# A change to a kernel

A Trainium2 kernel in raw Bass. Each change is traced through the code before it is run; then its result is given, and at the end why.

## The inputs

From the reference program:

~~~python
kernel_name = 'mk_conv_seq_d4_conv_nhwc384_r4_5c7c70'
~~~

The reference program's inputs, by name, type and shape:

~~~text
x: float32 [8, 16, 16, 96]
L0_conv_w1: float32 [16, 9, 8, 12, 12, 2]
L0_conv_b1: float32 [16, 9, 8, 12, 2]
L0_conv_norm1_w: float32 [96]
L0_conv_norm1_b: float32 [96]
L0_conv_norm2_w: float32 [96]
L0_conv_norm2_b: float32 [96]
L0_conv_mlp_w1: float32 [96, 384]
L0_conv_mlp_b1: float32 [384]
L0_conv_mlp_w2: float32 [384, 96]
L0_conv_mlp_b2: float32 [96]
L1_conv_Wu: float32 [96, 192]
L1_conv_bu: float32 [192]
L1_conv_Wv: float32 [96, 192]
L1_conv_bv: float32 [192]
L1_conv_Wo: float32 [192, 96]
L1_conv_bo: float32 [96]
L1_conv_r1_pw: float32 [1, 128]
L1_conv_r1_pb: float32 [128]
L1_conv_r1_lw: float32 [3, 128, 128]
L1_conv_r1_lb: float32 [3, 128]
L1_conv_r1_ow: float32 [128, 192]
L1_conv_r1_ob: float32 [192]
L1_conv_r2_pw: float32 [1, 128]
L1_conv_r2_pb: float32 [128]
L1_conv_r2_lw: float32 [3, 128, 128]
L1_conv_r2_lb: float32 [3, 128]
L1_conv_r2_ow: float32 [128, 192]
L1_conv_r2_ob: float32 [192]
L2_conv_ln_g: float32 [96]
L2_conv_ln_b: float32 [96]
L2_conv_w_in: float32 [384, 96]
L2_conv_w_out: float32 [96, 192]
L2_conv_f_wih_fw: float32 [288, 192]
L2_conv_f_whh_fw: float32 [288, 96]
L2_conv_f_bih_fw: float32 [288]
L2_conv_f_bhh_fw: float32 [288]
L2_conv_f_wih_rv: float32 [288, 192]
L2_conv_f_whh_rv: float32 [288, 96]
L2_conv_f_bih_rv: float32 [288]
L2_conv_f_bhh_rv: float32 [288]
L2_conv_b_wih_fw: float32 [288, 192]
L2_conv_b_whh_fw: float32 [288, 96]
L2_conv_b_bih_fw: float32 [288]
L2_conv_b_bhh_fw: float32 [288]
L2_conv_b_wih_rv: float32 [288, 192]
L2_conv_b_whh_rv: float32 [288, 96]
L2_conv_b_bih_rv: float32 [288]
L2_conv_b_bhh_rv: float32 [288]
L3_conv_ln_g: float32 [96]
L3_conv_ln_b: float32 [96]
L3_conv_w_in: float32 [384, 96]
L3_conv_w_out: float32 [96, 192]
L3_conv_f_wih_fw: float32 [288, 192]
L3_conv_f_whh_fw: float32 [288, 96]
L3_conv_f_bih_fw: float32 [288]
L3_conv_f_bhh_fw: float32 [288]
L3_conv_f_wih_rv: float32 [288, 192]
L3_conv_f_whh_rv: float32 [288, 96]
L3_conv_f_bih_rv: float32 [288]
L3_conv_f_bhh_rv: float32 [288]
L3_conv_b_wih_fw: float32 [288, 192]
L3_conv_b_whh_fw: float32 [288, 96]
L3_conv_b_bih_fw: float32 [288]
L3_conv_b_bhh_fw: float32 [288]
L3_conv_b_wih_rv: float32 [288, 192]
L3_conv_b_whh_rv: float32 [288, 96]
L3_conv_b_bih_rv: float32 [288]
L3_conv_b_bhh_rv: float32 [288]
~~~

## The kernel

This version passes the check below. Parts that the changes do not touch are left out, as marked.

~~~python
from contextlib import ExitStack
import numpy as np
import concourse.bass as bass
from concourse import mybir
F32 = mybir.dt.float32
F16 = mybir.dt.float16
ALU = mybir.AluOpType
ACT = mybir.ActivationFunctionType
P = 128
BATCH, SIDE, C = 8, 16, 96
SEQ = SIDE * SIDE
TOKENS = BATCH * SEQ
TILES = TOKENS // P
X_PARTS = 2
HALVES = SEQ // P
BANK = 512
KW = SIDE // 2 + 1
FREQS = SIDE * KW
BLOCKS = 8
BLOCK = C // BLOCKS
QUARTERS = 4
FQ = FREQS // QUARTERS
STACKED = 64 + FQ
COMPLEX = 2 * BLOCK
HIDDEN = 4 * C
CHUNKS = 2
D1 = CHUNKS * C
LAGS = 2 * SIDE - 1
RPE = 128
DEPTH = 3
GRUS = ("f_%s_fw", "b_%s_rv", "f_%s_rv", "b_%s_fw")
GATES = 3
STEPS = 8
CHUNK_COUNT = SEQ // STEPS
GROUPS = 2
PER = 2 * BATCH
def flat(ap):
    return ap.rearrange("p a b -> p (a b)")
def split_tokens(ap):
    return ap.rearrange("p (b t) -> p b t", b=BATCH)
class Norm:
    def __init__(self, nc, ctx, name, stream, out, eps, stats, centred=True):
        sb = lambda n, shape: ctx.enter_context(nc.sbuf_tensor(f"{name}_{n}", shape, F32))
        sem = lambda n: ctx.enter_context(nc.semaphore(f"{name}_{n}"))
# ... lines 45 to 57 left out
def norm_vector(e, n):
    count = 0
    def link(ins):
        nonlocal count
        count += 1
        ins.then_inc(n.chained, 1)
        e.wait_ge(n.chained, count)
# ... lines 65 to 68 left out
    if n.centred:
        e.tensor_scalar(n.power[:], n.moments[:, :, 1], n.eps, None, ALU.add).then_inc(n.power_ready, 1)
    else:
        link(e.tensor_tensor(n.work[:], n.moments[:, :, 0], n.moments[:, :, 0], ALU.mult))
        e.scalar_tensor_tensor(out=n.power[:], in0=n.moments[:, :, 1], scalar=n.eps, in1=n.work[:],
                               op0=ALU.add, op1=ALU.add).then_inc(n.power_ready, 1)
    e.wait_ge(n.root_ready, 1)
    link(e.reciprocal(n.guess[:], n.root[:]))
# ... lines 77 to 87 left out
def early_stats(e, stats, rows, tiles, written, count):
    e.wait_ge(written, count)
    for i in tiles:
        last = e.bn_stats(stats[:, i, :], rows[:, i, :])
    return last
def norm_scalar(e, n):
    e.wait_ge(n.power_ready, 1)
    e.activation(n.warm[:], n.warm[:], ACT.Sqrt)
    e.wait_ge(n.power_ready, 2)
    e.activation(n.root[:], n.power[:], ACT.Sqrt).then_inc(n.root_ready, 1)
def transposes(e, n, ident, banks, turned):
    for i in range(TILES):
        e.wait_ge(n.rows_ready, i + 1)
        e.transpose(banks[i // 4][0:C, (i % 4) * P:(i % 4 + 1) * P], n.out[:, i, :], ident[:]).then_inc(turned, 1)
def fourier(nc, d, stream, ident, coef, loaded_x, ident_loaded, stats):
    with ExitStack() as ctx:
        rows, spatial, residual = (ctx.enter_context(nc.sbuf_tensor("l0_" + n, [P, TILES, C], F32))
                                   for n in ("rows", "spatial", "residual"))
        banks = [ctx.enter_context(nc.psum_tensor(f"l0_bank{i}", [P, BANK], F32)) for i in range(8)]
        mix_frequencies(nc, d, stream, ident, coef, loaded_x, ident_loaded, rows, spatial, residual, banks, stats)
        mlp(nc, d, stream, spatial, residual, rows, banks, ident, stats)
def mix_frequencies(nc, d, stream, ident, coef, loaded_x, ident_loaded, rows, spatial, residual, banks, stats):
    with ExitStack() as ctx:
        sb = lambda n, shape, dt=F32: ctx.enter_context(nc.sbuf_tensor("l0_" + n, shape, dt))
        sem = lambda n: ctx.enter_context(nc.semaphore("l0_" + n))
# ... lines 113 to 145 left out
        PRODUCT_BANKS = -(-FQ // 8)
        CUTS = (0, 8, 20, FQ)
        SPREADS = len(CUTS) - 1
        def share(buffer, part):
            dims = "n b" if buffer is spread else "b"
            return buffer[:].rearrange(f"p (j f) {dims} -> p j f {dims}", j=QUARTERS)[:, :, 2 * CUTS[part]:2 * CUTS[part + 1]]
        rpe = Coefficients(nc, ctx, coef, ident, banks[PRODUCT_BANKS:])
        with nc.Block() as block:
            @block.sync
            def _(e):
                e.dma_start(dft[:], d["dft"]).then_inc(loaded, 16)
                e.dma_start(mask[:], d["mask"]).then_inc(loaded, 16)
                e.dma_start(affine[:], d["L0_norm1"]).then_inc(loaded, 16)
                e.dma_start(w_raw[:], d["L0_w1"]).then_inc(w_loaded, 16)
                e.dma_start(bias[:], d["L0_b1"]).then_inc(w_loaded, 16)
                rpe.load(e, d)
                e.dma_start(idft[:], d["idft"]).then_inc(w_loaded, 16)
            @block.gpsimd
            def _(e):
                e.memset(by_freq[:], 0.0).then_inc(w_ready, 1)
                for w in w_for:
                    e.memset(w[:, :, COMPLEX:32], 0.0).then_inc(w_ready, 1)
                rpe.guesses(e)
            @block.vector
            def _(e):
# ... lines 171 to 176 left out
                e.wait_ge(loaded, 48)
                e.tensor_scalar(shift0[:], affine[:, 1:2], float(SIDE), None, ALU.mult).then_inc(chained, 1)
                e.wait_ge(evacuated, BATCH)
                e.wait_ge(chained, 1)
                e.tensor_scalar(spectrum[:, 0, :], spectrum[:, 0, :], shift0[:], None, ALU.add).then_inc(shifted, 1)
                e.wait_ge(shifted, 1)
                for part in range(SPREADS):
                    for n in range(0, BLOCKS, 2):
                        e.tensor_scalar(share(spread, part)[:, :, :, n, :], share(spectrum, part), mask[:, n:n + 1], None,
                                        ALU.mult).then_inc(spread_ready, 1)
                bias_v = bias[:].rearrange("p (f n) -> p f n", n=BLOCKS)
                for k in range(PRODUCT_BANKS):
# ... lines 189 to 193 left out
                    for f in range(f0, f1):
                        ins = e.tensor_tensor(
                            mixed[:, :, f].rearrange("p (n b) -> p n b", b=BATCH),
                            banks[k][:, (f - f0) * 64:(f - f0 + 1) * 64].rearrange("p (n b) -> p n b", b=BATCH),
                            bias_v[:, f, :].unsqueeze(2).to_broadcast([P, BLOCKS, BATCH]), ALU.add)
                    ins.then_inc(biased, 1)
                rpe.finish(e)
# ... lines 201 to 208 left out
                for g in range(4):
# ... lines 210 to 214 left out
                    early_stats(e, stats, spatial, [HALVES * b + half for b in range(4 * pair, 4 * pair + 4)], spatial_ready, g + 1)
                e.tensor_tensor(residual[:], spatial[:], stream[:], ALU.add).then_inc(residual_ready, 1)
                e.wait_ge(residual_ready, 1)
            @block.scalar
            def _(e):
# ... lines 220 to 223 left out
                e.activation(w_for[0][:, :, 0:COMPLEX], w_raw[:].rearrange("p (f m) -> p f m", m=COMPLEX),
                             ACT.Copy).then_inc(w_ready, 1)
                e.activation(pair[1][:, :, :, 1], raw[:, :, :, 0], ACT.Copy).then_inc(w_ready, 1)
                e.activation(pair[1][:, :, :, 0], raw[:, :, :, 1], ACT.Copy, scale=-1.0).then_inc(w_ready, 1)
                e.wait_ge(loaded, 48)
                for b in range(BATCH):
                    e.wait_ge(transformed, b + 1)
                    e.activation(spectrum[:, :, b], banks[b][0:C, 0:2 * FREQS], ACT.Copy, scale=affine[:, 0:1])\
                        .then_inc(evacuated, 1)
                e.wait_ge(shifted, 1)
                for part in range(SPREADS):
                    for n in range(1, BLOCKS, 2):
                        e.activation(share(spread, part)[:, :, :, n, :], share(spectrum, part), ACT.Copy, scale=mask[:, n:n + 1])\
                            .then_inc(spread_ready_s, 1)
                e.wait_ge(biased, PRODUCT_BANKS)
# ... lines 239 to 241 left out
                for m in range(1, 16, 2):
                    e.wait_ge(turned, m + 1)
                    n, b0 = m // 2, 4 * (m % 2)
                    for pair in range(2):
                        src = banks[m % 8][0:FQ, :].rearrange("p (b j m) -> p b j m", b=4, j=QUARTERS)
                        dst = by_freq[64 * pair:64 * pair + FQ, b0:b0 + 4, n, :].rearrange("p b (j m) -> p b j m", j=2)
                        src = src[:, :, 2 * pair:2 * pair + 2, 0:COMPLEX]
                        e.activation(dst, src, ACT.Copy).then_inc(turn_saved_s, 1)
            @block.tensor
            def _(e):
# ... lines 252 to 261 left out
                for f in range(FQ):
                    k, f8 = divmod(f, 8)
                    for part in range(SPREADS):
                        if f == CUTS[part]:
                            e.wait_ge(spread_ready, BLOCKS // 2 * (part + 1))
                            e.wait_ge(spread_ready_s, BLOCKS // 2 * (part + 1))
                    if f8 == 0 and k <= DEPTH:
                        rpe.layer(e, k)
                    if f8 == 5 and k <= DEPTH:
                        rpe.turn(e, k)
                    if f == FQ - 1:
                        rpe.output(e)
                    for part in range(2):
                        for j in range(QUARTERS):
                            freq = j * FQ + f
                            last = e.matmul(banks[k][32 * j:32 * j + 32, f8 * 64:(f8 + 1) * 64],
                                            w_for[part][:, freq, :], flat(spread[:, 2 * freq + part, :, :]),
                                            start=(part == 0), stop=(part == 1), skip_group_check=True)
                    if f8 == 7 or f == FQ - 1:
                        last.then_inc(products, 1)
                e.wait_ge(rpe.finished, 1)
                for m in range(16):
                    n, b0 = m // 2, 4 * (m % 2)
                    e.wait_ge(relu_done, n + 1)
                    if m >= 8:
                        e.wait_ge(turn_saved_v if m % 2 == 0 else turn_saved_s, 2 * ((m - 8) // 2 + 1))
                    for b in range(4):
                        last = e.transpose(banks[m % 8][0:FQ, b * P:(b + 1) * P], mixed[:, n * BATCH + b0 + b, :], ident[:])
# ... lines 290 to 300 left out
def mlp(nc, d, stream, spatial, residual, rows, banks, ident, stats):
    with ExitStack() as ctx:
        sb = lambda n, shape, dt=F32: ctx.enter_context(nc.sbuf_tensor("mlp_" + n, shape, dt))
        sem = lambda n: ctx.enter_context(nc.semaphore("mlp_" + n))
        KH = HIDDEN // P
        NB = TOKENS // BANK
# ... lines 307 to 313 left out
        with nc.Block() as block:
            @block.sync
            def _(e):
                for dst, name in ((w1, "L0_mlp_w1"), (w2, "L0_mlp_w2"), (b1, "L0_mlp_b1"), (b2, "L0_mlp_b2"), (affine, "L0_norm2")):
                    e.dma_start(dst[:], d[name]).then_inc(loaded, 16)
            @block.gpsimd
            def _(e):
                e.wait_ge(loaded, 80)
                e.tensor_tensor(residual[:], residual[:], b2[:].unsqueeze(1).to_broadcast([P, TILES, C]), ALU.add)\
                    .then_inc(base, 1)
            @block.vector
            def _(e):
                norm_vector(e, norm)
                e.wait_ge(base, 1)
                for k in range(NB):
                    e.wait_ge(down, k + 1)
                    e.tensor_tensor(stream[:, 4 * k:4 * k + 4, :], residual[:, 4 * k:4 * k + 4, :],
                                    banks[6 + k % 2][:, 0:4 * C].rearrange("p (t c) -> p t c", c=C), ALU.add)\
                        .then_inc(added, 1)
                    early_stats(e, stats, stream, range(4 * k, 4 * k + 4), added, k + 1)
# ... lines 334 to 371 left out
class Coefficients:
    def __init__(self, nc, ctx, coef, ident, banks):
        sb = lambda n, shape, dt=F32: ctx.enter_context(nc.sbuf_tensor("rpe_" + n, shape, dt))
        sem = lambda n: ctx.enter_context(nc.semaphore("rpe_" + n))
# ... lines 376 to 397 left out
    def load(self, e, d):
        for dst, name in ((self.pos, "pos"), (self.rows, "rpe_rows"), (self.lw, "rpe_lw"), (self.ow, "rpe_ow"), (self.ob, "rpe_ob")):
            e.dma_start(dst[:], d[name]).then_inc(self.loaded, 16)
    def layer(self, e, i):
        if i == 0:
            e.wait_ge(self.loaded, 80)
            e.wait_ge(self.chained, 1)
        else:
            e.wait_ge(self.y_saved, i)
        for a in range(2):
            if i == 0:
                e.matmul(self.layer_bank[:, a, :], self.pos[:], self.rows[:, a, 0, :], start=True, stop=False)
            else:
                e.matmul(self.layer_bank[:, a, :], self.y_turned[:, a, :], self.lw[:, a, (i - 1) * RPE:i * RPE],
                         start=True, stop=False)
            e.matmul(self.layer_bank[:, a, :], self.ones[:], self.rows[:, a, 1 + i, :], start=False, stop=True)\
                .then_inc(self.product, 1)
    def turn(self, e, i):
        e.wait_ge(self.y_ready, 2 * i + 2)
        for a in range(2):
            e.transpose(self.turn_bank[:, a, :], self.y[:, a, :], self.ident[0:LAGS, 0:LAGS]).then_inc(self.turned, 1)
    def output(self, e):
        e.wait_ge(self.y_saved, DEPTH + 1)
        for a in range(2):
            for m in range(CHUNKS):
                e.matmul(self.out_bank[:, m, a, :], self.ow[:, a, m * C:(m + 1) * C], self.y_turned[:, a, :],
                         start=True, stop=True).then_inc(self.product, 1)
    def guesses(self, e):
        for i in range(DEPTH + 1):
            e.wait_ge(self.power_ready, i + 2)
            e.tensor_tensor(self.guess[:], self.power[:], self.exponent[:], ALU.pow).then_inc(self.guessed, 1)
    def link(self, e, ins):
        self.links += 1
        ins.then_inc(self.chained, 1)
        e.wait_ge(self.chained, self.links)
    def prepare(self, e):
        self.link(e, e.memset(self.ones[:], 1.0))
        e.memset(self.exponent[:], -0.5).then_inc(self.power_ready, 1)
    def normalise(self, e, i):
        x, power, guess, work, moments = self.x, self.power, self.guess, self.work, self.moments
        e.wait_ge(self.product, 2 * i + 2)
        if i == 0:
            self.link(e, e.tensor_scalar(x[:], self.layer_bank, 0.0, None, ALU.max))
        else:
            self.link(e, e.tensor_copy(x[:], self.layer_bank))
        for a in range(2):
# ... lines 444 to 447 left out
        self.link(e, last)
        self.link(e, e.tensor_tensor(work[:], moments[:, :, 0], moments[:, :, 0], ALU.mult))
        e.scalar_tensor_tensor(out=power[:], in0=moments[:, :, 1], scalar=1e-6, in1=work[:],
                               op0=ALU.add, op1=ALU.add).then_inc(self.power_ready, 1)
        e.wait_ge(self.guessed, i + 1)
        self.link(e, e.tensor_tensor(work[:], guess[:], guess[:], ALU.mult))
        self.link(e, e.tensor_tensor(work[:], work[:], power[:], ALU.mult))
        self.link(e, e.tensor_scalar(work[:], work[:], -0.5, 1.5, ALU.mult, ALU.add))
        self.link(e, e.tensor_tensor(work[:], work[:], guess[:], ALU.mult))
        for a in range(2):
            e.tensor_scalar(self.y[:, a, :], x[:, a, :], 0.0, work[:, a:a + 1], ALU.max, ALU.mult).then_inc(self.y_ready, 1)
    def turned_copy(self, e, i):
        e.wait_ge(self.turned, 2 * i + 2)
        e.tensor_copy(self.y_turned[:], self.turn_bank).then_inc(self.y_saved, 1)
    def finish(self, e):
        e.wait_ge(self.product, 2 * DEPTH + 2 + 2 * CHUNKS)
        e.tensor_tensor(self.coef[:], self.out_bank, self.ob[:].rearrange("p a m -> p m a").unsqueeze(3)
                        .to_broadcast([C, CHUNKS, 2, LAGS]), ALU.add).then_inc(self.finished, 1)
PE_LAGS = [(axis, lag) for axis, lags in ((0, range(-5, 5)), (1, range(-4, 4))) for lag in lags]
PE_LAGS.sort(key=lambda al: al != (0, 0))
DVE_LAGS = [(axis, lag) for axis in range(2) for lag in sorted(range(1 - SIDE, SIDE), key=abs) if (axis, lag) not in PE_LAGS]
def shifted(v, axis, lag):
    n = SIDE - abs(lag)
    to, of = (slice(lag, SIDE), slice(0, n)) if lag >= 0 else (slice(0, n), slice(-lag, SIDE))
    return to, of
def toeplitz(nc, d, stream, ident, coef, weights, stats):
    with ExitStack() as ctx:
        sb = lambda n, shape, dt=F32: ctx.enter_context(nc.sbuf_tensor("l1_" + n, shape, dt))
        sem = lambda n: ctx.enter_context(nc.semaphore("l1_" + n))
        NB = TOKENS // BANK
        NDIAG = 4
# ... lines 479 to 497 left out
        banks = [ctx.enter_context(nc.psum_tensor(f"l1_bank{i}", [P, BANK], F32)) for i in range(8)]
        with nc.Block() as block:
            @block.sync
            def _(e):
                for dst, name in ((w_uv, "L1_w_uv"), (b_uv, "L1_b_uv"), (w_o, "L1_w_o"), (b_o, "L1_b_o")):
                    e.dma_start(dst[:], d[name]).then_inc(loaded, 16)
                for split in splits:
                    split.load(e, d)
            @block.gpsimd
            def _(e):
                e.wait_ge(loaded, 64)
                e.tensor_tensor(base[:], stream[:], b_o[:].unsqueeze(1).to_broadcast([P, TILES, C]), ALU.add)\
                    .then_inc(based, 1)
                e.tensor_copy(coef_half[:], coef[:]).then_inc(coef_split, 1)
# ... lines 512 to 516 left out
                for m in range(CHUNKS):
                    for i, (axis, lag) in enumerate(PE_LAGS):
                        n = m * len(PE_LAGS) + i
                        if n >= NDIAG:
                            e.wait_ge(diag_used, n - NDIAG + 1)
                        at = lag + SIDE - 1
                        for part in range(2):
                            e.tensor_scalar(diag[:, n % NDIAG, part, :], ident[0:C, :], coef_parts[:, part, m, axis, at:at + 1],
                                            None, ALU.mult).then_inc(diag_ready, 1)
                for split in splits:
                    split.lo(e)
            @block.vector
            def _(e):
                norm_vector(e, norm)
                def rest_of_v(m):
                    e.wait_ge(v_hi_ready, NB * (m + 1))
                    e.tensor_tensor(v_lo[:, m, :], v[:, m, :], v_hi[:, m, :], ALU.subtract).then_inc(v_lo_ready, 1)
                def add_lag(m, i):
                    axis, lag = DVE_LAGS[i]
                    at = lag + SIDE - 1
                    to, of = shifted(v, axis, lag)
                    if axis == 0:
                        row = lambda s, t: t[:, m, :].rearrange("p (b r) -> p b r", b=BATCH)[:, :, s.start * SIDE:s.stop * SIDE]
                    else:
                        row = lambda s, t: t[:, m, :].rearrange("p (b r) -> p b r", r=SIDE)[:, :, s]
                    e.wait_ge(acc_step[m], i + 1)
                    e.scalar_tensor_tensor(out=row(to, acc), in0=row(of, v), scalar=coef[:, m, axis, at:at + 1],
                                           in1=row(to, acc), op0=ALU.mult, op1=ALU.add).then_inc(acc_step[m], 1)
                for m in range(CHUNKS):
                    e.memset(acc[:, m, :], 0.0).then_inc(acc_step[m], 1)
                rest_of_v(0)
                LEAD, COUNT = 6, len(DVE_LAGS)
# ... lines 549 to 557 left out
                for k in range(NB):
                    cols = slice(k * BANK, (k + 1) * BANK)
                    for m in range(CHUNKS):
                        e.wait_ge(conv_done, m + 1)
                        e.tensor_tensor(acc[:, m, cols], acc[:, m, cols], banks[4 * m + k][0:C, :], ALU.add)\
                            .then_inc(summed, 1)
                    for m in range(CHUNKS):
                        e.wait_ge(summed, CHUNKS * k + m + 1)
                        e.wait_ge(u_ready, NB * m + k + 1)
                        e.tensor_tensor(v[:, m, cols], acc[:, m, cols], u[:, m, cols], ALU.mult).then_inc(gated, 1)
                e.wait_ge(based, 1)
                for k in range(NB):
                    e.wait_ge(projected, k + 1)
                    e.tensor_tensor(stream[:, 4 * k:4 * k + 4, :], base[:, 4 * k:4 * k + 4, :],
                                    banks[k][:, 0:4 * C].rearrange("p (t c) -> p t c", c=C), ALU.add)\
                        .then_inc(added, 1)
                    early_stats(e, stats, stream, range(4 * k, 4 * k + 4), added, k + 1)
            @block.scalar
            def _(e):
                norm_scalar(e, norm)
                for k in range(NB):
                    e.wait_ge(turned, 4 * k + 4)
                    e.activation(xT[:, k * BANK:(k + 1) * BANK], banks[k][0:C, :], ACT.Copy).then_inc(copied, 1)
                e.wait_ge(loaded, 64)
                n = 0
                for uv in (1, 0):
                    for m in range(CHUNKS):
                        for k in range(NB):
# ... lines 586 to 589 left out
                            if uv == 0:
                                e.activation(u[:, m, cols], src, ACT.Silu, bias=bias).then_inc(u_ready, 1)
                            else:
                                e.activation(v[:, m, cols], src, ACT.Silu, bias=bias)
                                e.activation(v_hi[:, m, cols], src, ACT.Silu, bias=bias).then_inc(v_hi_ready, 1)
# ... lines 595 to 597 left out
            def _(e):
# ... lines 599 to 615 left out
                for m in range(CHUNKS):
                    for i, (axis, lag) in enumerate(PE_LAGS):
                        to, of = shifted(v, axis, lag)
                        if axis == 0:
                            row = lambda s, t: t.rearrange("p (b r) -> p b r", b=2)[:, :, s.start * SIDE:s.stop * SIDE]
                        else:
                            row = lambda s, t: t.rearrange("p (b r) -> p b r", r=SIDE)[:, :, s]
                        for step, (part, source) in enumerate(((0, v_hi), (1, v_hi), (0, v_lo))):
                            e.wait_ge(diag_ready, 2 * (m * len(PE_LAGS) + i) + 1 + (step > 0))
                            if i == 0 and step == 2:
                                e.wait_ge(v_lo_ready, m + 1)
                            for k in range(NB):
                                src = source[:, m, k * BANK:(k + 1) * BANK]
                                last = e.matmul(row(to, banks[4 * m + k][:]), diag[:, (m * len(PE_LAGS) + i) % NDIAG, part, :],
                                                row(of, src), start=(i == 0 and step == 0),
                                                stop=(i == len(PE_LAGS) - 1 and step == 2))
                        last.then_inc(diag_used, 1)
                    e.wait_ge(diag_used, (m + 1) * len(PE_LAGS))
# ... lines 634 to 642 left out
class GruWeights:
    def __init__(self, nc, ctx, layer):
        n = len(GRUS) * GATES
        self.layer = layer
        self.hidden = ctx.enter_context(nc.sbuf_tensor(f"{layer}_w_hidden", [C + 1, 2, n, P], F16))
        self.input = ctx.enter_context(nc.sbuf_tensor(f"{layer}_w_input", [C + 1, 2, n, P], F16))
        self.raw = ctx.enter_context(nc.sbuf_tensor(f"{layer}_wih_raw", [C, CHUNKS, n * P], F32))
        self.inner = ctx.enter_context(nc.sbuf_tensor(f"{layer}_inner", [C, CHUNKS, C], F32))
        self.raw_loaded = ctx.enter_context(nc.semaphore(f"{layer}_raw_loaded"))
class WeightSplit:
    def __init__(self, nc, ctx, weights):
        n = len(GRUS) * GATES
        layer = self.layer = weights.layer
        self.weights = weights
        self.hidden_raw = ctx.enter_context(nc.sbuf_tensor(f"{layer}_w_hidden_raw", [C + 1, n, P], F32))
        self.bias_raw = ctx.enter_context(nc.sbuf_tensor(f"{layer}_bias_raw", [C + 1, n, P], F32))
        self.loaded = ctx.enter_context(nc.semaphore(f"{layer}_w_raw_loaded"))
        self.hi_ready = ctx.enter_context(nc.semaphore(f"{layer}_w_hi_ready"))
        self.lo_ready = ctx.enter_context(nc.semaphore(f"{layer}_w_lo_ready"))
    def load(self, e, d):
        e.dma_start(self.hidden_raw[0:C], d[f"{self.layer}_whh"][0:C]).then_inc(self.loaded, 16)
        e.dma_start(self.hidden_raw[C:C + 1], d[f"{self.layer}_whh"][C:C + 1]).then_inc(self.loaded, 16)
        e.dma_start(self.bias_raw[C:C + 1], d[f"{self.layer}_bih"]).then_inc(self.loaded, 16)
        e.dma_start(self.weights.raw[:], d[f"{self.layer}_wih"]).then_inc(self.weights.raw_loaded, 16)
        e.dma_start(self.weights.inner[:], d[f"{self.layer}_w_inner"]).then_inc(self.weights.raw_loaded, 16)
    def hi(self, e):
        e.wait_ge(self.loaded, 48)
        e.activation(self.weights.hidden[:, 0], self.hidden_raw[:], ACT.Copy).then_inc(self.hi_ready, 1)
        e.activation(self.weights.input[C:C + 1, 0], self.bias_raw[C:C + 1], ACT.Copy).then_inc(self.hi_ready, 1)
    def lo(self, e):
        hidden, bias = self.weights.hidden, self.weights.input[C:C + 1]
        e.wait_ge(self.hi_ready, 1)
        e.tensor_tensor(hidden[:, 1], self.hidden_raw[:], hidden[:, 0], ALU.subtract).then_inc(self.lo_ready, 1)
        e.wait_ge(self.hi_ready, 2)
        e.wait_ge(self.lo_ready, 1)
        e.tensor_tensor(bias[:, 1], self.bias_raw[C:C + 1], bias[:, 0], ALU.subtract).then_inc(self.lo_ready, 1)
        e.wait_ge(self.lo_ready, 2)
def gru_layer(nc, d, layer, stream, ident, weights, stats, out_dram=None, stored=None):
    with ExitStack() as outer:
        sbo = lambda n, shape, dt=F32: outer.enter_context(nc.sbuf_tensor(f"{layer}_{n}", shape, dt))
        gate = sbo("gate", [C, CHUNKS, TOKENS])
        states = [sbo(f"states{g}", [C, SEQ + 1, PER, 2]) for g in range(GROUPS)]
        y = sbo("y", [C, CHUNKS, BATCH, SEQ])
        w_out = sbo("w_out", [C, CHUNKS, C])
        w_loaded = outer.enter_context(nc.semaphore(f"{layer}_w_loaded"))
        with ExitStack() as ctx:
            sb = lambda n, shape, dt=F32: ctx.enter_context(nc.sbuf_tensor(f"{layer}_{n}", shape, dt))
            forward = sb("forward", [C + 1, 2, BATCH, SEQ], F16)
            gru_input(nc, d, layer, stream, ident, weights, forward, gate, w_out, w_loaded, stats)
            gru_steps(nc, layer, weights, forward, states, y)
        gru_output(nc, layer, stream, gate, weights, y, w_out, w_loaded, stats, out_dram, stored)
def gru_input(nc, d, layer, stream, ident, weights, forward, gate, w_out, w_loaded, stats):
    with ExitStack() as ctx:
        sb = lambda n, shape, dt=F32: ctx.enter_context(nc.sbuf_tensor(f"{layer}i_{n}", shape, dt))
        sem = lambda n: ctx.enter_context(nc.semaphore(f"{layer}i_{n}"))
        NB = TOKENS // BANK
        W_BANKS = len(GRUS) * GATES * P // BANK
# ... lines 700 to 704 left out
        gate_parts = sb("gate_parts", [C, 2, D1], F16)
        x_hi, x_lo = flat(forward[0:C, 0]), flat(forward[0:C, 1])
        loaded, turned, scaled, projected = sem("loaded"), sem("turned"), sem("scaled"), sem("projected")
        hi_ready, lo_ready, gate_ready = sem("hi_ready"), sem("lo_ready"), sem("gate_ready")
        w_summed, w_parted = sem("w_summed"), sem("w_parted")
        gate_parted = sem("gate_parted")
        norm = Norm(nc, ctx, f"{layer}n", stream, rows, 1e-5, stats)
        banks = [ctx.enter_context(nc.psum_tensor(f"{layer}i_bank{i}", [P, BANK], F32)) for i in range(8)]
        order = [(m, k) for k in range(NB) for m in range(CHUNKS)]
        GATE_BANKS = (7, 0, 4, 5, 6)
        part_of = lambda part, b: weights.input[0:C, part].rearrange("p n q -> p (n q)")[:, b * BANK:(b + 1) * BANK]
        with nc.Block() as block:
            @block.sync
            def _(e):
                e.dma_start(w_gate[:], d[f"{layer}_w_gate"]).then_inc(loaded, 16)
                e.dma_start(affine[:], d[f"{layer}_ln"]).then_inc(loaded, 16)
                e.dma_start(w_out[:], d[f"{layer}_w_out"]).then_inc(w_loaded, 16)
            @block.gpsimd
            def _(e):
                e.memset(forward[C:C + 1, 0], 1.0)
            @block.vector
            def _(e):
                norm_vector(e, norm)
                e.wait_ge(gate_parted, 1)
                e.tensor_tensor(gate_parts[:, 1], w_gate[:], gate_parts[:, 0], ALU.subtract).then_inc(gate_parted, 1)
                for k in range(NB):
                    cols = slice(k * BANK, (k + 1) * BANK)
                    e.wait_ge(hi_ready, k + 1)
                    e.tensor_scalar(xT[:, cols], banks[k][0:C, :], affine[:, 0:1], affine[:, 1:2],
                                    ALU.mult, ALU.add).then_inc(scaled, 1)
                    e.wait_ge(scaled, k + 1)
                    e.tensor_tensor(x_lo[:, cols], xT[:, cols], x_hi[:, cols], ALU.subtract).then_inc(lo_ready, 1)
            @block.scalar
            def _(e):
                norm_scalar(e, norm)
                e.activation(minus[:], ident[0:C, 0:C], ACT.Copy, scale=-1.0).then_inc(w_parted, 1)
                e.wait_ge(loaded, 32)
                e.activation(gate_parts[:, 0], w_gate[:], ACT.Copy).then_inc(gate_parted, 1)
                def weight_high(b):
                    e.wait_ge(w_summed, b + 1)
                    e.activation(part_of(0, b), banks[4 + b][0:C, :], ACT.Copy).then_inc(w_parted, 1)
                def weight_low(b):
                    e.wait_ge(w_summed, W_BANKS + b + 1)
                    e.activation(part_of(1, b), banks[4 + b][0:C, :], ACT.Copy).then_inc(w_parted, 1)
                def input_high(k):
                    e.wait_ge(turned, 4 * k + 4)
                    e.activation(x_hi[:, k * BANK:(k + 1) * BANK], banks[k][0:C, :], ACT.Identity,
                                 scale=affine[:, 0:1], bias=affine[:, 1:2]).then_inc(hi_ready, 1)
                weight_high(0)
                input_high(0)
# ... lines 755 to 761 left out
                for i, (m, k) in enumerate(order):
                    e.wait_ge(projected, i + 1)
                    e.activation(gate[:, m, k * BANK:(k + 1) * BANK], banks[GATE_BANKS[i % 5]][0:C, :], ACT.Silu)\
                        .then_inc(gate_ready, 1)
            @block.tensor
            def _(e):
                def weight_product(b):
                    for m in range(CHUNKS):
                        last = e.matmul(banks[4 + b][0:C, :], weights.inner[:, m, :], weights.raw[:, m, b * BANK:(b + 1) * BANK],
                                        start=(m == 0), stop=False, skip_group_check=True)
                    last.then_inc(w_summed, 1)
                def turn(tiles):
                    for i in tiles:
                        e.wait_ge(norm.rows_ready, i + 1)
                        e.transpose(banks[i // 4][0:C, (i % 4) * P:(i % 4 + 1) * P], rows[:, i, :], ident[:]).then_inc(turned, 1)
# ... lines 777 to 800 left out
def gru_steps(nc, layer, weights, forward, states, y):
    with ExitStack() as ctx:
        sb = lambda n, shape, dt=F32: ctx.enter_context(nc.sbuf_tensor(f"{layer}s_{n}", shape, dt))
        sem = lambda n: ctx.enter_context(nc.semaphore(f"{layer}s_{n}"))
        pairs = lambda n, shape, dt=F32: [sb(f"{n}{g}", shape, dt) for g in range(GROUPS)]
        each = lambda n: [sem(f"{n}{g}") for g in range(GROUPS)]
        bank = lambda n: ctx.enter_context(nc.psum_tensor(f"{layer}s_{n}", [P, 4, PER, STEPS], F32))
        reset = pairs("reset", [C, 2, PER, 2])
        keep = pairs("keep", [C, 2, PER])
        renew = pairs("renew", [C, 2, PER, 2])
        terms = pairs("terms", [C, 2, PER, 2])
        h_hi = pairs("h_hi", [C + 1, 2, PER, 2], F16)
        h_lo = pairs("h_lo", [C, 2, PER], F16)
        zeros = sb("zeros", [C, PER, STEPS])
        reset_bank = [bank(f"reset_sum{g}") for g in range(GROUPS)]
        keep_bank = [bank(f"keep_sum{g}") for g in range(GROUPS)]
        cand_bank = [[bank(f"cand_sum{g}{p}") for p in range(2)] for g in range(GROUPS)]
        reset_sum = lambda g, p: reset_bank[g][:, p]
        keep_sum = lambda g, p: keep_bank[g][:, p]
        cand_sum = lambda g, p: cand_bank[g][p][:, 0:2].rearrange("p a c s -> p (a c) s").rearrange("p (c k) s -> p c k s", k=2)
        cand = lambda g, p, x: cand_bank[g][p][0:C, 2].rearrange("p c s -> p (c s)")[:, x * 2 * PER:(x + 1) * 2 * PER]
        warm = sb("warm", [C, 1])
        prepared = sem("prepared")
        reset_summed, keep_summed = each("reset_summed"), each("keep_summed")
        advanced, cand_ready = each("advanced"), each("cand_ready")
        updated, hi_ready, lo_ready = each("updated"), each("hi_ready"), each("lo_ready")
        zeroed = each("zeroed")
        RESET_ZEROED, KEEP_ZEROED = 0, 1
        PREPARED = 2 + 7 * GROUPS
        with nc.Block() as block:
            @block.vector
            def _(e):
                e.memset(warm[:], 0.0).then_inc(prepared, 1)
                e.memset(zeros[:], 0.0).then_inc(prepared, 1)
                for g in range(GROUPS):
                    for buffer in (reset[g], renew[g], terms[g], h_lo[g]):
                        e.memset(buffer[:], 0.0).then_inc(prepared, 1)
                    e.memset(states[g][:, 0], 0.0).then_inc(prepared, 1)
                    e.memset(h_hi[g][0:C], 0.0).then_inc(prepared, 1)
                    e.memset(h_hi[g][C:C + 1], 1.0).then_inc(prepared, 1)
                e.wait_ge(prepared, PREPARED)
                for s, n in ((updated[1], 1), (hi_ready[0], 1), (hi_ready[1], 1), (lo_ready[0], 1)):
                    e.sem_inc(s, n)
                BEFORE = (0, 1)
                def candidate(g, q):
                    p, s = q // STEPS % 2, q % STEPS
                    x = q % 2
                    e.wait_ge(advanced[g], 5 * q + 2)
                    e.tensor_tensor_scan(cand(g, p, x), flat(reset[g][:, x]), flat(cand_sum(g, p)[0:C, :, :, s]), 0.0,
                                         ALU.mult, ALU.add).then_inc(cand_ready[g], 1)
                def kept_part(g, q):
                    x = q % 2
                    e.wait_ge(advanced[g], 5 * q + 3)
                    e.tensor_tensor(terms[g][:, x, :, 1], keep[g][:, x], states[g][:, q, :, 1], ALU.mult)\
                        .then_inc(advanced[g], 1)
                def new_state(g, q):
                    x = q % 2
                    e.wait_ge(advanced[g], 5 * q + 5)
                    e.tensor_tensor_scan(flat(h_hi[g][0:C, x]), flat(renew[g][:, x]), flat(terms[g][:, x]), 0.0,
                                         ALU.mult, ALU.add).then_inc(hi_ready[g], 1)
                    e.tensor_tensor_scan(flat(states[g][:, q + 1]), flat(renew[g][:, x]), flat(terms[g][:, x]), 0.0,
                                         ALU.mult, ALU.add).then_inc(updated[g], 1)
                def rest(g, q):
                    e.wait_ge(updated[g], q + 1 + BEFORE[g])
                    e.tensor_tensor(h_lo[g][:, q % 2], states[g][:, q + 1, :, 1], h_hi[g][0:C, q % 2, :, 1],
                                    ALU.subtract).then_inc(lo_ready[g], 1)
                for q in range(SEQ):
                    candidate(0, q)
                    rest(1, q - 1)
                    kept_part(0, q)
                    new_state(0, q)
                    candidate(1, q)
                    rest(0, q)
                    kept_part(1, q)
                    new_state(1, q)
                e.wait_ge(updated[1], SEQ + BEFORE[1])
            @block.gpsimd
            def _(e):
                hist = [x[:, 1:, :, 1].rearrange("p t (j b) -> p t j b", b=BATCH) for x in states]
                mates = [((0, 0), (1, 1)), ((0, 1), (1, 0))]
                for q in range(SEQ // 2, SEQ, STEPS):
                    for g in range(GROUPS):
                        e.wait_ge(updated[g], q + STEPS + (0, 1)[g])
                    for t in (q, SEQ - q - STEPS):
                        end = SEQ - 1 - t - STEPS
                        for m in range(CHUNKS):
                            (g0, j0), (g1, j1) = mates[m]
                            mirrored = hist[g1][:, SEQ - 1 - t:end if end >= 0 else None:-1, j1, :]
                            e.tensor_tensor(y[:, m, :, t:t + STEPS].rearrange("p b t -> p t b"),
                                            hist[g0][:, t:t + STEPS, j0, :], mirrored, ALU.add)
            @block.scalar
            def _(e):
                e.wait_ge(prepared, 1)
                e.activation(warm[:], warm[:], ACT.Sigmoid)
                e.wait_ge(prepared, PREPARED)
                for q in range(SEQ):
                    p, s = q // STEPS % 2, q % STEPS
                    x = q % 2
                    renewed = 1 <= q // STEPS < CHUNK_COUNT - 1
                    for g in range(GROUPS):
                        e.wait_ge(reset_summed[g], q + 1)
                        e.activation(reset[g][:, x, :, 1], reset_sum(g, p)[0:C, :, s], ACT.Sigmoid).then_inc(advanced[g], 1)
                        e.wait_ge(keep_summed[g], q + 1)
                        e.activation(keep[g][:, x], keep_sum(g, p)[0:C, :, s], ACT.Sigmoid).then_inc(advanced[g], 1)
                        e.activation(renew[g][:, x, :, 1], keep_sum(g, p)[0:C, :, s], ACT.Sigmoid, scale=-1.0)
                        e.wait_ge(cand_ready[g], q + 1)
                        e.activation(terms[g][:, x, :, 0], cand(g, p, x).rearrange("p (c k) -> p c k", k=2)[:, :, 1], ACT.Tanh).then_inc(advanced[g], 1)
                        if renewed and s == RESET_ZEROED:
                            e.activation(reset_sum(g, 1 - p)[0:C], zeros[:], ACT.Copy).then_inc(zeroed[g], 1)
                        if renewed and s == KEEP_ZEROED:
                            e.activation(keep_sum(g, 1 - p)[0:C], zeros[:], ACT.Copy).then_inc(zeroed[g], 1)
            @block.tensor
            def _(e):
                RESET, KEEP, CAND = 0, 1, 2
                def inputs(g, gate, chunk):
                    p, out = chunk % 2, []
                    last = SEQ - 1 - (chunk + 1) * STEPS
                    cols = (slice(chunk * STEPS, (chunk + 1) * STEPS),
                            slice(SEQ - 1 - chunk * STEPS, last if last >= 0 else None, -1))[g]
                    for j in range(2):
                        mine = slice(j * BATCH, (j + 1) * BATCH)
                        dst = (reset_sum(g, p)[:, mine], keep_sum(g, p)[:, mine], cand_sum(g, p)[:, mine, 1])[gate]
                        for wp, xp in ((0, 0), (1, 0), (0, 1)):
                            rows = C if xp else C + 1
                            first = j == 0 and (wp, xp) == (0, 0) and (gate == CAND or chunk == 0)
                            out.append((dst, weights.input[0:rows, wp, GATES * (2 * g + j) + gate, :],
                                        forward[0:rows, xp, :, cols], first))
                    return out
                def run(product):
                    dst, lhsT, rhs, start = product
                    return e.matmul(dst, lhsT, rhs, start=start, stop=False, skip_group_check=True)
                def share(products, s, first):
                    if s < first:
                        return []
                    n, steps = len(products), STEPS - first
                    return products[round((s - first) * n / steps):round((s - first + 1) * n / steps)]
                for g in range(GROUPS):
                    for gate in (RESET, CAND, KEEP):
                        for product in inputs(g, gate, 0):
                            run(product)
                e.wait_ge(prepared, PREPARED)
                for q in range(SEQ):
                    p, s = q // STEPS % 2, q % STEPS
                    x = (q + 1) % 2
                    following = q // STEPS + 1
                    for g in range(GROUPS):
                        def add(gate, wp, xp, j):
                            mine = slice(j * BATCH, (j + 1) * BATCH)
                            rows = C if xp else C + 1
                            rhs = h_lo[g][:, x, mine] if xp else h_hi[g][:, x, mine, 1]
                            dst = (reset_sum(g, p)[:, mine, s], keep_sum(g, p)[:, mine, s], cand_sum(g, p)[:, mine, 0, s])[gate]
                            return e.matmul(dst, weights.hidden[0:rows, wp, GATES * (2 * g + j) + gate, :], rhs,
                                            start=False, stop=False, skip_group_check=True)
                        def ahead(gate, first):
                            if following < CHUNK_COUNT:
                                for product in share(inputs(g, gate, following), s, first):
                                    run(product)
                        e.wait_ge(hi_ready[g], q + 1)
                        before, at = divmod(q - 1, STEPS)
                        zeroing = 1 <= before < CHUNK_COUNT - 1 and at in (RESET_ZEROED, KEEP_ZEROED)
                        for gate in (CAND, KEEP, RESET) if zeroing and at == RESET_ZEROED else (RESET, CAND, KEEP):
                            if zeroing and gate == (RESET if at == RESET_ZEROED else KEEP):
                                e.wait_ge(zeroed[g], 2 * (before - 1) + (1 if at == RESET_ZEROED else 2))
                            for j in range(2):
                                add(gate, 0, 0, j)
                                add(gate, 1, 0, j)
                        ahead(RESET, RESET_ZEROED + 1)
                        e.wait_ge(lo_ready[g], q + 1)
                        add(RESET, 0, 1, 0)
                        add(RESET, 0, 1, 1).then_inc(reset_summed[g], 1)
                        add(CAND, 0, 1, 0)
                        add(CAND, 0, 1, 1).then_inc(advanced[g], 1)
                        ahead(KEEP, KEEP_ZEROED + 1)
                        add(KEEP, 0, 1, 0)
                        add(KEEP, 0, 1, 1).then_inc(keep_summed[g], 1)
                        ahead(CAND, 0)
def gru_output(nc, layer, stream, gate, weights, y, w_out, w_loaded, stats, out_dram, stored):
    with ExitStack() as ctx:
        sb = lambda n, shape, dt=F32: ctx.enter_context(nc.sbuf_tensor(f"{layer}o_{n}", shape, dt))
        sem = lambda n: ctx.enter_context(nc.semaphore(f"{layer}o_{n}"))
        NB = TOKENS // BANK
        s_tok = sb("s_tok", [C, CHUNKS, BATCH, SEQ])
        silu_done, gated, projected, added = sem("silu_done"), sem("gated"), sem("projected"), sem("added")
        banks = [ctx.enter_context(nc.psum_tensor(f"{layer}o_bank{i}", [P, BANK], F32)) for i in range(NB)]
        spare = ctx.enter_context(nc.psum_tensor(f"{layer}o_spare", [P, BANK], F32))
        WARM = 9
        half_of = lambda h: slice(h * P, (h + 1) * P)
        def tiles_of(rows, k):
            first = 8 * (k % 2) + k // 2
            return rows[:, first:first + 2 * 4 - 1:2, :]
        with nc.Block() as block:
            @block.vector
            def _(e):
                def apply_gate(h, m):
                    e.wait_ge(silu_done, 2 * h + m + 1)
                    e.tensor_tensor(s_tok[:, m, :, half_of(h)], y[:, m, :, half_of(h)],
                                    gate[:, m].rearrange("p (b t) -> p b t", b=BATCH)[:, :, half_of(h)],
                                    ALU.mult).then_inc(gated, 1)
                apply_gate(0, 0)
                apply_gate(0, 1)
                apply_gate(1, 0)
                apply_gate(1, 1)
                for k in range(NB):
                    e.wait_ge(projected, k + 1)
                    mine = tiles_of(stream, k)
                    e.tensor_tensor(mine, mine, banks[k][:, 0:4 * C].rearrange("p (t c) -> p t c", c=C), ALU.add).then_inc(added, 1)
                    if out_dram is None:
                        first = 8 * (k % 2) + k // 2
                        early_stats(e, stats, stream, range(first, first + 8, 2), added, k + 1)
            @block.scalar
            def _(e):
                for h in range(2):
                    for m in range(CHUNKS):
                        part = y[:, m, :, half_of(h)]
                        e.activation(part, part, ACT.Silu).then_inc(silu_done, 1)
            @block.tensor
            def _(e):
                for _ in range(WARM):
                    e.matmul(spare[:], weights.hidden[:, 0, 0, :], weights.hidden[:, 0, 0:4, :], start=True, stop=True)
                e.wait_ge(w_loaded, 16)
                for k in range(NB):
                    h = k // 2
                    e.wait_ge(gated, CHUNKS * (h + 1))
                    for t in range(4):
                        for m in range(CHUNKS):
                            last = e.matmul(banks[k][:, t * C:(t + 1) * C], s_tok[:, m, 4 * (k % 2) + t, half_of(h)],
                                            w_out[:, m, :], start=(m == 0), stop=(m == CHUNKS - 1))
                    last.then_inc(projected, 1)
            if out_dram is not None:
                @block.sync
                def _(e):
                    for k in range(NB):
                        e.wait_ge(added, k + 1)
                        e.dma_start(tiles_of(out_dram, k), tiles_of(stream, k)).then_inc(stored, 16)
                    e.wait_ge(stored, 16 * NB)
def build(nc, d, out):
    with ExitStack() as ctx:
        stream = ctx.enter_context(nc.sbuf_tensor("stream", [P, TILES, C], F32))
        ident = ctx.enter_context(nc.sbuf_tensor("ident", [P, P], F32))
        coef = ctx.enter_context(nc.sbuf_tensor("coef", [C, CHUNKS, 2, LAGS], F32))
        loaded_x = [ctx.enter_context(nc.semaphore(f"loaded_x{h}")) for h in range(X_PARTS)]
        ident_loaded = ctx.enter_context(nc.semaphore("ident_loaded"))
        stats = ctx.enter_context(nc.sbuf_tensor("stats", [P, TILES, 6], F32))
        stored = ctx.enter_context(nc.semaphore("stored"))
        with nc.Block() as block:
            @block.sync
            def _(e):
                x = d["x"].rearrange("(t p) c -> p t c", p=P)
                for h in range(X_PARTS):
                    tiles = slice(h * TILES // X_PARTS, (h + 1) * TILES // X_PARTS)
                    e.dma_start(stream[:, tiles], x[:, tiles]).then_inc(loaded_x[h], 16)
                e.dma_start(ident[:], d["ident"]).then_inc(ident_loaded, 16)
# ... lines 1053 to 1119 left out
def kernel(**inputs):
    import concourse.bacc as bacc
    from concourse.bass_utils import run_bass_kernel_spmd
    nc = bacc.Bacc("TRN2", target_bir_lowering=False, num_devices=1)
    arrays = {n: np.ascontiguousarray(a) for n, a in layouts(inputs).items()}
    arrays |= {n: np.ascontiguousarray(a, np.float32) for n, a in constants().items()}
    dram = {n: nc.dram_tensor(f"in_{n}", list(a.shape), F32, kind="ExternalInput").ap() for n, a in arrays.items()}
    out = nc.dram_tensor("out", [TOKENS, C], F32, kind="ExternalOutput").ap()
    build(nc, dram, out)
    r = run_bass_kernel_spmd(nc, [{f"in_{n}": a for n, a in arrays.items()}], core_ids=[0])
    return r.results[0]["out"].reshape(BATCH, SIDE, SIDE, C)
~~~

## The check

Each version is built for the chip and then run in the instruction-level simulator with its race detector on. The run must end, and the outputs must be finite and agree with the reference within bounds. A version can fail by a data race, a semaphore race, a deadlock, NaN or inf, wrong values, a read of memory that it has not written, or a refusal by the build. The simulator fills memory that was never written with NaN and refuses most reads of bytes that still belong to an earlier tile. The race detector takes semaphore waits and drains, with what follows from them, as order. Queue order serves between TensorE's matmuls and transposes, except in the row-tile case below; on another engine it does not order a compute instruction's write after an earlier compute instruction's read, whatever the distance. It also counts as data races, when nothing orders them, two engines on one PSUM bank and 32-partition quadrant, reads included; two matmuls from different row tiles of one tiling mode into one bank and quadrant; and two Pool instructions in which different Q7 cores both read or both write the same 16 partitions, the cores being counted from each operand's start partition. A wait on an engine's compute instruction covers its earlier compute instructions. Most reads of SBUF or PSUM bytes last written under another tensor's name are refused, padding included.

## Change 1, to the kernel above

~~~diff
--- before.py
+++ after.py
@@ -856,12 +856,10 @@
                 def new_state(g, q):
                     x = q % 2
                     e.wait_ge(advanced[g], 5 * q + 5)
-                    e.tensor_tensor_scan(flat(h_hi[g][0:C, x]), flat(renew[g][:, x]), flat(terms[g][:, x]), 0.0,
-                                         ALU.mult, ALU.add).then_inc(hi_ready[g], 1)
                     e.tensor_tensor_scan(flat(states[g][:, q + 1]), flat(renew[g][:, x]), flat(terms[g][:, x]), 0.0,
                                          ALU.mult, ALU.add).then_inc(updated[g], 1)
                 def rest(g, q):
-                    e.wait_ge(updated[g], q + 1 + BEFORE[g])
+                    e.wait_ge(hi_ready[g], q + 2)
                     e.tensor_tensor(h_lo[g][:, q % 2], states[g][:, q + 1, :, 1], h_hi[g][0:C, q % 2, :, 1],
                                     ALU.subtract).then_inc(lo_ready[g], 1)
                 for q in range(SEQ):
@@ -897,9 +895,14 @@
                     p, s = q // STEPS % 2, q % STEPS
                     x = q % 2
                     renewed = 1 <= q // STEPS < CHUNK_COUNT - 1
+                    def high_half(g, q):
+                        e.wait_ge(updated[g], q + 1 + (0, 1)[g])
+                        e.activation(h_hi[g][0:C, q % 2, :, 1], states[g][:, q + 1, :, 1], ACT.Copy).then_inc(hi_ready[g], 1)
                     for g in range(GROUPS):
                         e.wait_ge(reset_summed[g], q + 1)
                         e.activation(reset[g][:, x, :, 1], reset_sum(g, p)[0:C, :, s], ACT.Sigmoid).then_inc(advanced[g], 1)
+                        if q + g >= 1:
+                            high_half(1 - g, q - 1 + g)
                         e.wait_ge(keep_summed[g], q + 1)
                         e.activation(keep[g][:, x], keep_sum(g, p)[0:C, :, s], ACT.Sigmoid).then_inc(advanced[g], 1)
                         e.activation(renew[g][:, x, :, 1], keep_sum(g, p)[0:C, :, s], ACT.Sigmoid, scale=-1.0)
@@ -958,22 +961,25 @@
                         e.wait_ge(hi_ready[g], q + 1)
                         before, at = divmod(q - 1, STEPS)
                         zeroing = 1 <= before < CHUNK_COUNT - 1 and at in (RESET_ZEROED, KEEP_ZEROED)
-                        for gate in (CAND, KEEP, RESET) if zeroing and at == RESET_ZEROED else (RESET, CAND, KEEP):
+                        def high(gate):
                             if zeroing and gate == (RESET if at == RESET_ZEROED else KEEP):
                                 e.wait_ge(zeroed[g], 2 * (before - 1) + (1 if at == RESET_ZEROED else 2))
                             for j in range(2):
                                 add(gate, 0, 0, j)
                                 add(gate, 1, 0, j)
+                        for gate in (CAND, RESET) if zeroing and at == RESET_ZEROED else (RESET, CAND):
+                            high(gate)
                         ahead(RESET, RESET_ZEROED + 1)
                         e.wait_ge(lo_ready[g], q + 1)
                         add(RESET, 0, 1, 0)
                         add(RESET, 0, 1, 1).then_inc(reset_summed[g], 1)
                         add(CAND, 0, 1, 0)
                         add(CAND, 0, 1, 1).then_inc(advanced[g], 1)
-                        ahead(KEEP, KEEP_ZEROED + 1)
+                        high(KEEP)
                         add(KEEP, 0, 1, 0)
                         add(KEEP, 0, 1, 1).then_inc(keep_summed[g], 1)
-                        ahead(CAND, 0)
+                        for gate, first in ((KEEP, KEEP_ZEROED + 1), (CAND, 0)):
+                            ahead(gate, first)
 def gru_output(nc, layer, stream, gate, weights, y, w_out, w_loaded, stats, out_dram, stored):
     with ExitStack() as ctx:
         sb = lambda n, shape, dt=F32: ctx.enter_context(nc.sbuf_tensor(f"{layer}o_{n}", shape, dt))
~~~

### Trace

1. The diff, hunk by hunk.
 - Vector `new_state`: the fp16 scan into `h_hi[g][0:C, x]` with its `hi_ready[g]` increment is removed; the scan into `states[g]` stays.
 - Vector `rest`: its wait moves from `updated[g]` to `hi_ready[g]` at `q + 2`.
 - Scalar: new `high_half(g, q)` waits on `updated[g]`, copies `states[g][:, q + 1, :, 1]` to `h_hi[g][0:C, q % 2, :, 1]`, increments `hi_ready[g]`; it is called for the other group after each `reset` activation except the first.
 - Tensor: the high products become `high(gate)`. RESET and CAND run early; KEEP moves after the CAND low products.
 - Tensor: `ahead(KEEP, ...)` moves from before the KEEP low products to after `keep_summed[g]` is incremented. `ahead(CAND, 0)` keeps its place at the end.

2. Semaphore start values. `e.sem_inc` gives `updated[1]`, `hi_ready[0]`, `hi_ready[1]` and `lo_ready[0]` one each. `rest(1, -1)` at q=0 waits `hi_ready[1] >= 1`, already met, and gives `lo_ready[1]` its 1. It reads `states[1][:, 0]` and `h_hi[1][0:C, 1]`, both memset before `e.wait_ge(prepared, PREPARED)`. No unwritten byte is read.

3. Could the new cross-engine loop stall? At q=0, PE passes `hi_ready[0] >= 1` and `lo_ready[0] >= 1`, giving `reset_summed[0]=1`, one step of `advanced[0]`, and `keep_summed[0]=1`. Scalar writes reset (no `high_half`, since `q + g` is 0), then keep and renew. Vector runs `candidate(0,0)` at `advanced[0] >= 2`, `rest(1,-1)`, `kept_part(0,0)` at 3; scalar writes terms; `new_state(0,0)` at 5 sets `updated[0]=1`. For g=1, PE has `hi_ready[1]=1` and `lo_ready[1]=1`, so `reset_summed[1]=1`; scalar runs `high_half(0, 0)` at `updated[0] >= 1`, giving `hi_ready[0]=2`, which releases `rest(0, 0)`.
 At q=1, g=0, scalar runs `high_half(1, 0)` with `updated[1] >= 2`, which is 1 plus `new_state(1,0)`. It raises `hi_ready[1]` to 2 for PE and `rest(1, 0)`. Middle trip q=100: `high_half(1, 99)` needs `updated[1] >= 101`, which is 1+100, and `rest(1, 99)` needs `hi_ready[1] >= 101`, also 1+100. Last trip q=255: `high_half(0, 255)` gives `hi_ready[0]=257`, what `rest(0, 255)` asks. `rest(1, 255)` is never called, so the missing `high_half(1, 255)` leaves no waiter. There is no deadlock.

4. Is `hi_ready` now open to a semaphore race, having increments from two engines? The first scalar increment of `hi_ready[0]` follows `updated[0] >= 1`, from a Vector instruction later than the `sem_inc`. That of `hi_ready[1]` follows `updated[1] >= 2`, which needs `new_state(1,0)`, also later. Afterwards only scalar increments them. This closes.

5. Slots of `h_hi`. `high_half(g, q)` overwrites slot `q % 2`, read by PE in trip q-1, where `x = (q + 1) % 2` is that slot. For g=0 scalar has passed `reset_summed[1] >= q+1`, which PE increments after all of trip q-1. For g=1 the call in trip q writes slot `(q-1) % 2`, last read by PE in trip q-2, and `reset_summed[0] >= q+1` covers it. The older Vector reader `rest(g, q-2)` lies before `new_state(g, q)`, which `updated[g]` covers. The moved KEEP high products are also inside their own trip. In `h_hi[g][0:C]` the column with last index 0 stays zero and PE reads only `h_hi[g][:, x, mine, 1]`.

6. `rest` reads `states` from a Vector scan but no longer waits directly on `updated`. `high_half` waited `updated[g]` and its increment is what `rest` waits for, so the order follows. Its write of `h_lo` slot `q % 2` comes after PE trip q-1 by the chain of step 5. The ACT Copy reads SBUF fp32 and writes SBUF fp16, 96 partitions from 0: legal operands, and the value is the state rounded to fp16.

7. High products and zeroing. With `at == RESET_ZEROED` the order is CAND, RESET, and the wait for `zeroed[g]` stays in front of the RESET products. KEEP always runs through `high(KEEP)`, with its own wait when `at == KEEP_ZEROED`. Within a trip all KEEP products of the current column still precede `keep_summed[g]`. Sums stay complete.

8. Moved `ahead(KEEP, KEEP_ZEROED + 1)`. Which bank does it write? `keep_sum = lambda g, p: keep_bank[g][:, p]`, and `keep_bank` has one `bank(...)` per group of shape `[P, 4, PER, STEPS]` in F32: 4·16·8·4 = 2048 bytes per partition, one whole bank. Both parities p=0 and p=1 therefore share one PSUM bank. By contrast `cand_bank[g][p]` is a separate bank per parity.

9. Does anything run on that bank at the same time? At q=2, s=2, p=0, following=1, g=0: `share(inputs(0, KEEP, 1), 2, 2)` has n=6 and steps=6, so it returns product 0, a matmul into `keep_sum(0, 1)[:, 0:8]`. PE order is now `add(KEEP, 0, 1, 1).then_inc(keep_summed[g], 1)`, then that matmul, with no wait between.
 Meanwhile scalar does `e.wait_ge(keep_summed[g], q + 1)` and then `e.activation(keep[g][:, x], keep_sum(g, p)[0:C, :, s], ACT.Sigmoid)` and the `renew` activation, both reading `keep_bank[0][0:96, 0]`.
 The matmul writes 128 partitions of the same bank, so quadrants 0 to 2 are shared. The Trainium skill's PSUM page says that two engines on one bank and quadrant collide even at different addresses, and that the collision is an error with wrong reads.

10. Is there any hidden order? The next PE wait after the moved call is at g=1, `e.wait_ge(hi_ready[g], q + 1)`, later than the matmul. The earlier waits, `hi_ready[0] >= 3` and `lo_ready[0] >= 3`, concern state 1 and say nothing about trip 2's keep read. Scalar's wait is met before the matmul, so it does not order it either. In the old order `ahead(KEEP)` sat before the KEEP low products, so `keep_summed` covered it, and the next writes to the bank came after the following `hi_ready`. The pair is unordered from s=2 to s=7 in every chunk with a follower, for both groups.

11. Other places. `ahead(RESET, ...)` still precedes `reset_summed[g]`, so the reset bank is ordered. `ahead(CAND, 0)` writes `cand_bank[g][1 - p]`, whose last users, Vector and scalar in trip q-1, lie before `hi_ready[g] >= q+1`. Keep zeroing at s=1 meets no `ahead(KEEP)`, as `first` is 2.

12. Weighing. The semaphore counts close, and the new fp16 copy is ordered. The one fault is step 9: from q=2, PE writes the KEEP bank of a group while scalar may read it, with no wait in between. It is unordered on every schedule, so the race detector should report a PSUM bank conflict. The forecast is a data race.

Verdict before the run: it fails with a data race (chance of passing: 4 in 100).

### Result

The version failed with a data race.

~~~text
PsumBankConflict: PSUM bank conflict (core 0): Activation READ(L2s_keep_sum0) and the earlier PE WRITE(L2s_keep_sum0) both use PSUM bank 2, partitions 0-31, and nothing orders them: the earlier instruction is PE instruction #1167 and engine Activation is only synchronized with PE instructions through #1166.
Prior Instruction I-11678 :  PE Matmult out=[dt.float32@L2s_keep_sum0_set+128:[[512, 128], [1, 64]]] in=[dt.float16@L2_forward_set+8:[[4096, 97], [256, 8], [1, 8]], dt.float16@L2_w_input_set+128:[[3072, 97], [1, 128]]] start_tensor_calc=False stop_tensor_calc=False tile_size=(128, 128) tile_position=(0, 0) 
Current Instruction I-6845 : ACT Activation wait:S[L2s_keep_summed0]>=3 out=[dt.float32@L2s_keep0_set:[[32, 96], [1, 16]]] in=[dt.float32@L2s_keep_sum0_set+2:[[512, 96], [8, 16]], 0, 1, 0] func=ActivationFunctionType.Sigmoid  update:S[L2s_advanced0]++1
~~~

## Why change 1 failed

Another version passed the same check. Against the failing version:

~~~diff
--- before.py
+++ after.py
@@ -976,10 +976,10 @@
                         add(CAND, 0, 1, 0)
                         add(CAND, 0, 1, 1).then_inc(advanced[g], 1)
                         high(KEEP)
+                        ahead(KEEP, KEEP_ZEROED + 1)
                         add(KEEP, 0, 1, 0)
                         add(KEEP, 0, 1, 1).then_inc(keep_summed[g], 1)
-                        for gate, first in ((KEEP, KEEP_ZEROED + 1), (CAND, 0)):
-                            ahead(gate, first)
+                        ahead(CAND, 0)
 def gru_output(nc, layer, stream, gate, weights, y, w_out, w_loaded, stats, out_dram, stored):
     with ExitStack() as ctx:
         sb = lambda n, shape, dt=F32: ctx.enter_context(nc.sbuf_tensor(f"{layer}o_{n}", shape, dt))
~~~

`keep_sum(g, p)` is `keep_bank[g][:, p]`. One group's bank holds 4·16·8 fp32 = 2048 bytes per partition, so both parities share one PSUM bank.

At q=2, g=0, PE attaches `keep_summed[g]` to `add(KEEP, 0, 1, 1)`, raising it to 3. PE then runs `ahead(KEEP, KEEP_ZEROED + 1)` with no wait between. `share(...)` with s=2, first=2 and six products yields product 0, the matmul into `keep_sum(0, 1)[:, 0:8]`. The message shows it: output offset 128, 64 elements, weight offset 128, `forward` offset 8.

The Activation waiting for `L2s_keep_summed0>=3` reads the same bank's parity 0. It is synchronized through PE #1166; the matmul is #1167. The deciding rule, from the check's text and the PSUM page, is that two engines on one bank and quadrant conflict even at different addresses.

The repair puts `ahead(KEEP, KEEP_ZEROED + 1)` before the KEEP low products, so the increment follows those matmuls; the tensor-engine page has matmuls complete in program order. The next writes to the bank wait on a later `hi_ready[g]`, which depends through `updated[g]` and `advanced[g]` on Activation having read it. This cures the fault.

A chip would be harmed when the accesses overlap: the PSUM page reports `PSUM_COLLISION`, status 1004 and wrong reads (not run here).

The trace in hindsight. Steps 8 to 10 decided it: the shared bank, the q=2 product and the missing wait all match the message. Step 11 is false in "whose last users, Vector and scalar in trip q-1": `cand_bank[g][1 - p]` was last used by them in trip q-1 only when s=0. At later s that trip uses parity p, and in the first chunk the other parity has no such user yet. The step's conclusion stands, since any such use is older still. The other counts hold: `hi_ready[0]` ends at 257, as `rest(0, 255)` asks, and `rest(1, 255)` is never called. The passing version keeps the new scalar `h_hi` copy, so the doubts of steps 3 to 7 about counts and slot reuse are settled for the check.

To carry over. When a matmul moves past the instruction that carries the semaphore increment, check whether its output shares a PSUM bank and quadrant with what the released engine reads, even if the columns are disjoint.
